# A change to a kernel

A Trainium2 kernel in Tile for eight cores. Each change is traced through the code before it is run; then its result is given, and at the end why.

## The reference

~~~python
import numpy as np
import jax
import jax.numpy as jnp
def _softmax(x, axis=-1):
    return jax.nn.softmax(x, axis=axis)
def _gelu(x):
    return jax.nn.gelu(x, approximate=True)
def _silu(x):
    return jax.nn.silu(x)
def _sigmoid(x):
    return jax.nn.sigmoid(x)
def _layernorm(x, axis=-1, eps=1e-05):
    m = jnp.mean(x, axis=axis, keepdims=True)
    v = jnp.var(x, axis=axis, keepdims=True)
    return (x - m) / jnp.sqrt(v + eps)
def _scatter_add(tgt, idx, src, axis=0):
    return tgt.at[idx].add(src)
def _segment_sum(src, seg, n):
    return jax.ops.segment_sum(src, seg, n)
kernel_name = 'mk_flamingo_gated_d1_seqx_r4_2f8323'
def setup_float32(seed: int=0):
    np.random.seed(seed)
    _w = jnp.asarray
    def _rec_inputs():
        import jax
        import jax.numpy as jnp
        _rk = jax.random.key(0)
        x = -7.109e-05 + 0.9999 * jax.random.normal(jax.random.fold_in(_rk, 1), (16, 128, 1024), jnp.float32)
        _lenS = 128 - jax.random.randint(jax.random.fold_in(_rk, 7), (16,), 0, max(1, 128 // 4) + 1, jnp.int32)
        _lenS2 = 128 - jax.random.randint(jax.random.fold_in(_rk, 8), (16,), 0, max(1, 128 // 4) + 1, jnp.int32)
        _ctx_4096P = jax.random.normal(jax.random.fold_in(_rk, 11), (16, 16, 1024), jnp.float32)
        _ctx_4096c = jax.random.dirichlet(jax.random.fold_in(_rk, 511), 0.3 * jnp.ones((16,), jnp.float32), (16, 128))
        _ctx_4096t = jnp.einsum('bsk,bkd->bsd', _ctx_4096c, _ctx_4096P)
        _ctx_4096t = _ctx_4096t * jax.lax.rsqrt(jnp.mean(jnp.square(_ctx_4096t)) + 1e-12) * 0.953939
        ctx_4096 = -2.6191e-05 + 0.999952 * (_ctx_4096t + 0.3 * jax.random.normal(jax.random.fold_in(_rk, 611), (16, 128, 1024), jnp.float32))
        _g = jax.random.normal(jax.random.fold_in(_rk, 9001), (2, 1), jnp.float32)
        _g = jnp.sign(_g) * jnp.maximum(jnp.abs(_g), 1.0) + (_g == 0) * 1.0
        g_xattn = _g[0]
        g_ffn = _g[1]
        return (x, ctx_4096, g_xattn, g_ffn)
    x, ctx_4096, g_xattn, g_ffn = _rec_inputs()
    def _L0_xattn_setup():
        import jax, jax.numpy as jnp
        import numpy as np
        TEXT_DIM = 1024
        FEATURE_DIM = 1024
        def _xavier_uniform(key, shape):
            fan_in, fan_out = (shape[1], shape[0])
            limit = float(np.sqrt(6.0 / (fan_in + fan_out)))
            return jax.random.uniform(key, shape, jnp.float32, -limit, limit)
        key = jax.random.key(0)
        k1, k2, k3, k4 = jax.random.split(key, 4)
        text = jax.random.normal(k1, (8, 512, TEXT_DIM), jnp.float32)
        features = jax.random.normal(k2, (8, 144, FEATURE_DIM), jnp.float32)
        Wq = _xavier_uniform(k3, (FEATURE_DIM, TEXT_DIM))
        bq = jnp.zeros((FEATURE_DIM,), jnp.float32)
        Wk = _xavier_uniform(k4, (FEATURE_DIM, FEATURE_DIM))
        bk = jnp.zeros((FEATURE_DIM,), jnp.float32)
        return {'text': text, 'features': features, 'Wq': Wq, 'bq': bq, 'Wk': Wk, 'bk': bk}
    _L0_xattn_all = _L0_xattn_setup()
    _L0_xattn_in = {k: v for k, v in _L0_xattn_all.items() if k in ('Wq', 'bq', 'Wk', 'bk')}
    del _L0_xattn_all
    def _L0_ffn_setup():
        import jax, jax.numpy as jnp
        import numpy as np
        IN_F = 1024
        OUT_F = 1024
        RANK = 8
        NUM_EXPERTS = 64
        TOP_K = 16
        ROUTER_DIM = 16
        ALPHA = 32
        SCALING = ALPHA / TOP_K
        BOTTLENECK = NUM_EXPERTS * RANK
        key = jax.random.key(0)
        ks = jax.random.split(key, 5)
        x = jax.random.normal(ks[0], (4, 1024, IN_F), dtype=jnp.float32)
        bound_a = float(np.sqrt(6.0 / IN_F))
        A_w = jax.random.uniform(ks[1], (BOTTLENECK, IN_F), jnp.float32, -bound_a, bound_a)
        B_w = jax.random.normal(ks[2], (OUT_F, BOTTLENECK), dtype=jnp.float32) * 0.02
        Wq_w = jax.random.normal(ks[3], (ROUTER_DIM, IN_F), dtype=jnp.float32) * 0.02
        keys = jax.random.normal(ks[4], (NUM_EXPERTS, ROUTER_DIM), dtype=jnp.float32) * 0.01
        return {'x': x, 'A_w': A_w, 'B_w': B_w, 'Wq_w': Wq_w, 'keys': keys}
    _L0_ffn_all = _L0_ffn_setup()
    _L0_ffn_in = {k: v for k, v in _L0_ffn_all.items() if k in ('A_w', 'B_w', 'Wq_w', 'keys')}
    del _L0_ffn_all
    return {'x': x, 'ctx_4096': ctx_4096, 'g_xattn': g_xattn, 'g_ffn': g_ffn, 'L0_xattn_Wq': _L0_xattn_in['Wq'], 'L0_xattn_bq': _L0_xattn_in['bq'], 'L0_xattn_Wk': _L0_xattn_in['Wk'], 'L0_xattn_bk': _L0_xattn_in['bk'], 'L0_ffn_A_w': _L0_ffn_in['A_w'], 'L0_ffn_B_w': _L0_ffn_in['B_w'], 'L0_ffn_Wq_w': _L0_ffn_in['Wq_w'], 'L0_ffn_keys': _L0_ffn_in['keys']}
def reference_float32(x, ctx_4096, g_xattn, g_ffn, L0_xattn_Wq, L0_xattn_bq, L0_xattn_Wk, L0_xattn_bk, L0_ffn_A_w, L0_ffn_B_w, L0_ffn_Wq_w, L0_ffn_keys):
    import jax
    import jax.numpy as jnp
    def _L0_xattn_ref(text, features, Wq, bq, Wk, bk):
        import jax, jax.numpy as jnp
        import numpy as np
        TEXT_DIM = 1024
        FEATURE_DIM = 1024
        def _xavier_uniform(key, shape):
            fan_in, fan_out = (shape[1], shape[0])
            limit = float(np.sqrt(6.0 / (fan_in + fan_out)))
            return jax.random.uniform(key, shape, jnp.float32, -limit, limit)
        Q = jnp.einsum('btx,dx->btd', text, Wq) + bq
        K = jnp.einsum('bpx,dx->bpd', features, Wk) + bk
        scale = 1.0 / jnp.sqrt(jnp.asarray(K.shape[-1], K.dtype))
        scores = jnp.einsum('btd,bpd->btp', Q, K) * scale
        attn = jax.nn.softmax(scores, axis=-1)
        attended = jnp.einsum('btp,bpd->btd', attn, features)
        return attended
    def _L0_ffn_ref(x, A_w, B_w, Wq_w, keys):
        import jax, jax.numpy as jnp
        import numpy as np
        IN_F = 1024
        OUT_F = 1024
        RANK = 8
        NUM_EXPERTS = 64
        TOP_K = 16
        ROUTER_DIM = 16
        ALPHA = 32
        SCALING = ALPHA / TOP_K
        BOTTLENECK = NUM_EXPERTS * RANK
        q = jnp.einsum('bsd,rd->bsr', x, Wq_w)
        scores = jnp.einsum('bsr,er->bse', q, keys)
        top_vals, top_idx = jax.lax.top_k(scores, TOP_K)
        top_w = jax.nn.softmax(top_vals, axis=-1)
        gate = jnp.sum(jax.nn.one_hot(top_idx, NUM_EXPERTS, dtype=top_w.dtype) * top_w[..., None], axis=-2)
        z = jnp.einsum('bsd,nd->bsn', x, A_w)
        z = z.reshape(*z.shape[:-1], NUM_EXPERTS, RANK)
        z_gated = (z * gate[..., None]).reshape(*z.shape[:-2], BOTTLENECK)
        out = jnp.einsum('bsn,on->bso', z_gated, B_w) * SCALING
        return out
    x = x + jnp.tanh(g_xattn[0]) * _L0_xattn_ref(_layernorm(x, axis=-1), ctx_4096, L0_xattn_Wq, L0_xattn_bq, L0_xattn_Wk, L0_xattn_bk)
    x = x + jnp.tanh(g_ffn[0]) * _L0_ffn_ref(_layernorm(x, axis=-1), L0_ffn_A_w, L0_ffn_B_w, L0_ffn_Wq_w, L0_ffn_keys)
    return x
_drawn_inputs = setup_float32
def setup_float32(seed=0):
    import zlib
    import numpy as np
    out = dict(_drawn_inputs(seed))
    spreads = {'L0_xattn_bq': (0.0, 0.52), 'L0_xattn_bk': (0.0, 0.8)}
    factors = {}
    for name, (base, spread) in spreads.items():
        noise = np.random.default_rng([zlib.crc32(name.encode()), seed]).standard_normal(out[name].shape)
        drawn = base * np.exp(spread * noise) if base else spread * noise
        out[name] = jnp.asarray(drawn.astype(out[name].dtype))
    for name, factor in factors.items():
        out[name] = (out[name] * factor).astype(out[name].dtype)
    return out
def setup_inputs():
    return {k: jnp.asarray(v).astype(jnp.bfloat16) for k, v in setup_float32(0).items()}
def reference(**inputs):
    out = reference_float32(**{k: v.astype(jnp.float32) for k, v in inputs.items()})
    return jax.tree.map(lambda v: v.astype(jnp.bfloat16), out)
~~~

## The kernel

This version passes the check below.

~~~python
import concourse.bass as bass
from concourse import mybir
from concourse.libnrt import (
    PhysicalAddress,
    get_dma_mask_from_physical,
    logical_to_physical_core_id,
)
from concourse.masks import make_identity
BF = mybir.dt.bfloat16
F32 = mybir.dt.float32
AF = mybir.ActivationFunctionType
OP = mybir.AluOpType
AX = mybir.AxisListType
EPS = 1e-5
NEG = -3.0e38
ALL8 = ("core_a", "core_b", "hbm")
def input_shard_spec():
    return {
        "x": (ALL8, None, None),
        "ctx_4096": (ALL8, None, None),
        "L0_xattn_Wq": (None, ("core_a", "core_b")),
        "L0_xattn_Wk": (None, "hbm"),
        "L0_ffn_A_w": (ALL8, None),
        "L0_ffn_B_w": (ALL8, None),
    }
def _to_rank0(arm):
    rank = arm.logical % 8
    me = int(arm) % 128
    dst = logical_to_physical_core_id(arm.logical - rank, arm.node_id_4, trn_type="TRN2")
    pa = PhysicalAddress.from_phys(dst)
    return rank, pa, get_dma_mask_from_physical(me, dst)
def kernel(tc, ins, outs):
    nc = tc.nc
    x, ctx = ins["x"], ins["ctx_4096"]
    Wq, Wk = ins["L0_xattn_Wq"], ins["L0_xattn_Wk"]
    bq = ins["L0_xattn_bq"]
    A, B = ins["L0_ffn_A_w"], ins["L0_ffn_B_w"]
    Wr, keys = ins["L0_ffn_Wq_w"], ins["L0_ffn_keys"]
    gx, gf = ins["g_xattn"], ins["g_ffn"]
    out = outs[0]
    GROUPS = [list(range(8))]
    RUNS = [((1, 3), (3, 6), (6, 8)), ((1, 6), (6, 8)), ((1, 3), (3, 6), (6, 8)), ((1, 3), (3, 6), (6, 8))]
    with (
        tc.sbuf_pool(name="main", bufs=1) as sb,
        tc.sbuf_pool(name="work", bufs=2) as wk,
        tc.psum_pool(name="ps", bufs=4) as ps,
        tc.psum_pool(name="acc", bufs=1) as pacc,
    ):
        mall = [sb.tile([128, 8, 514], BF, name=f"mall{c}") for c in range(2)]
        wall_a = sb.tile([128, 8, 512], BF, name="wall_a")
        wall_b = sb.tile([128, 8, 512], BF, name="wall_b")
        gat = [
            [sb.tile([128, hi - lo, 512], BF, name=f"gat{p}_{lo}") for lo, hi in RUNS[p]] for p in range(4)
        ]
        wq_sb = sb.tile([128, 8, 256], BF, name="wq_sb")
        wk_sb = [sb.tile([128, 8, 256], BF, name=f"wk_sb{c}") for c in range(2)]
        bq_sb = sb.tile([128, 8], BF, name="bq_sb")
        xs = [sb.tile([128, 1024], BF, name=f"xs{b}") for b in range(2)]
        cs = [sb.tile([128, 1024], BF, name=f"cs{b}") for b in range(2)]
        a_sb = sb.tile([64, 1024], BF, name="a_sb")
        b_sb = sb.tile([128, 512], BF, name="b_sb")
        wr_sb = sb.tile([16, 1024], BF, name="wr_sb")
        key_sb = sb.tile([64, 16], BF, name="key_sb")
        g_sb = sb.tile([128, 2], BF, name="g_sb")
        wq_v = Wq.rearrange("(p k) c -> p k c", k=8)
        wk_v = Wk.rearrange("(p k) c -> p k c", k=8)
        for i in range(2):
            ks = slice(4 * i, 4 * i + 4)
            nc.sync.dma_start(wk_sb[0][:, ks, :], wk_v[:, ks, 0:256])
            nc.scalar.dma_start(wq_sb[:, ks, :], wq_v[:, ks, :])
        nc.scalar.dma_start(bq_sb[:], bq.rearrange("(p k) -> p k", k=8))
        nc.sync.dma_start(xs[0][:], x[0])
        nc.scalar.dma_start(wr_sb[:], Wr[:, :])
        nc.scalar.dma_start(key_sb[:], keys[:, :])
        nc.scalar.dma_start(xs[1][:], x[1])
        nc.sync.dma_start(wk_sb[1][:], wk_v[:, :, 256:512])
        nc.scalar.preload_act_table_set("natural_log_exp_and_others")
        warm = sb.tile([128, 512], BF, name="warm")
        nc.vector.memset(warm[:], 0.0)
        eps_t = sb.tile([128, 1], F32, name="eps_t")
        nc.vector.memset(eps_t[:], EPS)
        ident = sb.tile([128, 128], BF, name="ident")
        make_identity(nc, ident[:])
        x2p = [[pacc.tile([128, 512], F32, name=f"x2_{b}{h}") for h in range(2)] for b in range(2)]
        with tc.collective(
            replica_groups=GROUPS,
            shared_outs=[t[:] for t in (*mall, wall_a, wall_b, *(t for g in gat for t in g))],
            sems=15,
        ) as cc:
            s_m, s_wa, s_wb = cc.sems[0:2], cc.sems[2], cc.sems[3]
            s_g = [cc.sems[4:7], cc.sems[7:9], cc.sems[9:12], cc.sems[12:15]]
            def keep_warm(n, pw=None):
                pw = pw or ps.tile([128, 512], F32, name="pw", tag="ps")
                for _ in range(n):
                    nc.tensor.matmul(pw[:], warm[:, 0:128], warm[:], start=True, stop=True)
            def m_mm(c, k0, k1):
                for k in range(k0, k1):
                    for i in range(2):
                        nc.tensor.matmul(
                            x2p[c][i][:, 0:256], wq_sb[:, k, i * 128 : (i + 1) * 128], wk_sb[c][:, k, :],
                            start=(k == 0), stop=(k == 7),
                        )
            def m_send(c):
                mine = sb.tile([128, 514], BF, name=f"mine{c}")
                pm = x2p[c]
                pu = ps.tile([128, 2], F32, name=f"pu{c}", tag="ps")
                for y in range(2):
                    for k in range(8):
                        nc.tensor.matmul(
                            pu[:, y : y + 1], wk_sb[c][:, k, y * 128 : (y + 1) * 128], bq_sb[:, k : k + 1],
                            start=(k == 0), stop=(k == 7),
                        )
                if c:
                    nc.vector.tensor_copy(mine[:, 0:256], pm[0][:, 0:256])
                else:
                    nc.scalar.copy(mine[:, 0:256], pm[0][:, 0:256])
                nc.scalar.copy(mine[:, 256:512], pm[1][:, 0:256])
                nc.scalar.mul(mine[:, 512:514], pu[:], 1.0 / 32)
                inc = cc.remote_dma_broadcast_einops(mall[c][:], mine[:], remote_sem=s_m[c], repeat="R p f -> S p R f")
                cc.wait_inc(s_m[c], inc, acquire=[mall[c][:]])
            xnT = sb.tile([128, 8, 2, 128], BF, name="xnT")
            rstd1 = [sb.tile([128, 1], F32, name=f"rstd1_{b}") for b in range(2)]
            h1 = [sb.tile([128, 1], F32, name=f"hl_{b}") for b in range(2)]
            st1 = [sb.tile([128, 2, 6], F32, name=f"st{b}") for b in range(2)]
            mv1 = [sb.tile([128, 2], F32, name=f"mv{b}") for b in range(2)]
            xn = [sb.tile([128, 1024], BF, name=f"xn{b}") for b in range(2)]
            def ln1_stats(b, h):
                nc.vector.bn_stats(st1[b][:, h, :], xs[b][:, h * 512 : (h + 1) * 512])
            def ln1_rstd(b):
                nc.vector.bn_aggr(mv1[b][:], st1[b][:].rearrange("p a b -> p (a b)"))
                ln = wk.tile([128, 1], F32, name="ln")
                nc.scalar.activation(ln[:], mv1[b][:, 1:2], AF.Ln, bias=eps_t[:])
                nc.scalar.activation(rstd1[b][:], ln[:], AF.Exp, scale=-0.5)
                nc.scalar.mul(h1[b][:], ln[:], 0.5)
            def ln1_xn(b):
                nc.vector.tensor_scalar(xn[b][:], xs[b][:], mv1[b][:, 0:1], rstd1[b][:], OP.subtract, OP.mult)
            def xn_trans(b):
                px = [ps.tile([128, 4, 128], BF, name=f"px{j}", tag="ps") for j in range(2)]
                for k in range(8):
                    nc.tensor.transpose(px[k // 4][:, k % 4, :], xn[b][:, k * 128 : (k + 1) * 128], ident[:])
                nc.vector.tensor_copy(xnT[:, 0:4, b, :], px[0][:])
                nc.scalar.copy(xnT[:, 4:8, b, :], px[1][:])
            wm_a = sb.tile([128, 512], BF, name="wm_a")
            wm_b = sb.tile([128, 512], BF, name="wm_b")
            asum = sb.tile([64, 1], F32, name="asum")
            ac = sb.tile([64, 1024], BF, name="ac")
            def a_center():
                nc.scalar.activation(ac[:], a_sb[:], AF.Identity, accum_out=asum[:])
                nc.vector.tensor_scalar(asum[:], asum[:], 1.0 / 1024, None, OP.mult)
                nc.vector.tensor_scalar(ac[:], a_sb[:], asum[:], None, OP.subtract)
            def a_share():
                pa = ps.tile([128, 8, 64], BF, name="pa", tag="ps")
                for k in range(8):
                    nc.tensor.transpose(pa[:, k, :], ac[:, k * 128 : (k + 1) * 128], ident[:64, :64])
                nc.vector.tensor_copy(wm_a[:], pa[:].rearrange("p k n -> p (k n)"))
                inc = cc.remote_dma_broadcast_einops(wall_a[:], wm_a[:], remote_sem=s_wa, repeat="R p f -> S p R f")
                cc.wait_inc(s_wa, inc, acquire=[wall_a[:]])
            def b_share():
                pb = ps.tile([128, 4, 128], BF, name="pb", tag="ps")
                for k in range(4):
                    nc.tensor.transpose(pb[:, k, :], b_sb[:, k * 128 : (k + 1) * 128], ident[:])
                nc.scalar.copy(wm_b[:], pb[:].rearrange("p k n -> p (k n)"))
            def b_send():
                inc = cc.remote_dma_broadcast_einops(wall_b[:], wm_b[:], remote_sem=s_wb, repeat="R p f -> S p R f")
                cc.wait_inc(s_wb, inc, acquire=[wall_b[:]])
            gT = sb.tile([128, 8, 256], BF, name="gT")
            uf = [sb.tile([128, 2, 2], F32, name=f"uf{c}") for c in range(2)]
            flip, spare = [0], [0]
            def g_tile(h, yy, b, act=None):
                c, y2 = divmod(yy, 2)
                if b and not c:
                    spare[0] ^= 1
                    pg = x2p[1][spare[0]][:, 0:128]
                else:
                    pg = ps.tile([128, 128], F32, name="pg", tag="ps")[:]
                for k in range(8):
                    ab, i = divmod(k, 2)
                    c0 = i * 256 + y2 * 128
                    nc.tensor.matmul(
                        pg, mall[c][:, ab * 2 + h, c0 : c0 + 128], xnT[:, k, b, :],
                        start=(k == 0), stop=(k == 7),
                    )
                dst = gT[:, h * 4 + yy, b * 128 : (b + 1) * 128]
                flip[0] ^= 1
                if act is not None:
                    flip[0] = act
                if flip[0]:
                    nc.scalar.activation(dst, pg, AF.Identity, bias=uf[c][:, h, y2 : y2 + 1], scale=1.0 / 32)
                else:
                    nc.vector.tensor_scalar(dst, pg, 1.0 / 32, uf[c][:, h, y2 : y2 + 1], OP.mult, OP.add)
            T = [dict(), dict()]
            cT = sb.tile([128, 8, 2, 128], BF, name="cT")
            def c_trans(b):
                T[b]["pc"] = pc = [ps.tile([128, 4, 128], BF, name=f"pc{j}", tag="ps") for j in range(2)]
                for k in range(8):
                    nc.tensor.transpose(pc[k // 4][:, k % 4, :], cs[b][:, k * 128 : (k + 1) * 128], ident[:])
            def c_evac(b):
                nc.vector.tensor_copy(cT[:, 0:4, b, :], T[b]["pc"][0][:])
                nc.scalar.copy(cT[:, 4:8, b, :], T[b]["pc"][1][:])
            tg = sb.tile([128, 2], F32, name="tg")
            tgr = [sb.tile([128, 1], F32, name=f"tgr{b}") for b in range(2)]
            def gates():
                neg1 = sb.tile([128, 2], F32, name="neg1")
                nc.gpsimd.memset(neg1[:], -1.0)
                nc.gpsimd.tensor_scalar(tg[:], g_sb[:], 40.0, None, OP.min)
                nc.scalar.activation(tg[:], tg[:], AF.Exp, scale=2.0)
                nc.gpsimd.tensor_scalar(tg[:], tg[:], 1.0, None, OP.add)
                nc.gpsimd.tensor_tensor(tg[:], tg[:], neg1[:], OP.pow)
                nc.gpsimd.tensor_scalar(tg[:], tg[:], -2.0, 1.0, OP.mult, OP.add)
                for b in range(2):
                    nc.gpsimd.tensor_scalar(tgr[b][:], tg[:, 0:1], rstd1[b][:], None, OP.mult)
                nc.gpsimd.tensor_scalar(tg[:, 1:2], tg[:, 1:2], 2.0, None, OP.mult)
            rsum = sb.tile([16, 1], F32, name="rsum")
            wrc = sb.tile([16, 1024], BF, name="wrc")
            keyT = sb.tile([16, 64], BF, name="keyT")
            wrT = sb.tile([128, 8, 64], BF, name="wrT")
            def router_sum():
                nc.scalar.activation(wrc[:], wr_sb[:], AF.Identity, accum_out=rsum[:])
            def router_weights():
                nc.vector.tensor_scalar(rsum[:], rsum[:], 1.0 / 1024, None, OP.mult)
                nc.vector.tensor_scalar(wrc[:], wr_sb[:], rsum[:], None, OP.subtract)
            def router_keys():
                pk = ps.tile([16, 64], BF, name="pk", tag="ps")
                nc.tensor.transpose(pk[:], key_sb[:], ident[:64, :64])
                nc.vector.tensor_copy(keyT[:], pk[:])
            def router_weights_mm():
                pr = ps.tile([128, 8, 64], F32, name="pr", tag="ps")
                for k in range(8):
                    nc.tensor.matmul(pr[:, k, :], wrc[:, k * 128 : (k + 1) * 128], keyT[:], start=True, stop=True)
                nc.scalar.copy(wrT[:], pr[:])
            def scores(b):
                d = T[b]
                d["pS"] = pS = ps.tile([128, 128], F32, name="pS", tag="ps")
                for n, k in enumerate((0, 4, 1, 5, 2, 6, 3, 7)):
                    nc.tensor.matmul(
                        pS[:], gT[:, k, b * 128 : (b + 1) * 128], cT[:, k, b, :], start=(n == 0), stop=(n == 7)
                    )
            def row_max(b):
                T[b]["nmx"] = nmx = wk.tile([128, 1], F32, name="nmx")
                nc.vector.reduce_max(nmx[:], T[b]["pS"][:], axis=AX.X, negate=True)
            def softmax(b):
                d = T[b]
                nmx = d["nmx"]
                P = wk.tile([128, 128], F32, name="P")
                rs = wk.tile([128, 1], F32, name="rs")
                nc.scalar.activation(P[:], d["pS"][:], AF.Exp, bias=nmx[:], accum_out=rs[:])
                ri = wk.tile([128, 1], F32, name="ri")
                nc.vector.reciprocal(ri[:], rs[:])
                d["Pn"] = Pn = [wk.tile([128, 128], BF, name=f"Pn{j}") for j in range(2)]
                for j in (b, 1 - b):
                    nc.vector.tensor_scalar(Pn[j][:], P[:], ri[:], tg[:, 0:1] if j else tgr[b][:], OP.mult, OP.mult)
            def x_part(b):
                for h in range(2):
                    nc.tensor.matmul(
                        x2p[b][h][:], ident[:], xs[b][:, h * 512 : (h + 1) * 512],
                        start=True, stop=False, skip_group_check=True,
                    )
            def p_trans(b):
                d = T[b]
                d["PT"] = PT = [wk.tile([128, 128], BF, name=f"PT{j}") for j in range(2)]
                for j in (b, 1 - b):
                    pT = ps.tile([128, 128], BF, name="pT", tag="ps")
                    nc.tensor.transpose(pT[:], d["Pn"][j][:], ident[:])
                    if b:
                        nc.vector.tensor_copy(PT[j][:], pT[:])
                    else:
                        nc.scalar.copy(PT[j][:], pT[:])
            def y_mm(b):
                d = T[b]
                d["yT"] = yT = wk.tile([128, 8, 128], BF, name="yT")
                for h in range(2):
                    pt = ps.tile([128, 4, 128], F32, name="pt", tag="ps")
                    for k in range(4):
                        c0 = (h * 4 + k) * 128
                        if h or b:
                            nc.tensor.matmul(pt[:, k, :], ident[:], xnT[:, h * 4 + k, b, :], start=True, stop=False)
                        nc.tensor.matmul(pt[:, k, :], cs[b][:, c0 : c0 + 128], d["PT"][0][:], start=not (h or b), stop=True)
                    hs = slice(h * 4, h * 4 + 4)
                    if h or b:
                        nc.scalar.copy(yT[:, hs, :], pt[:])
                    else:
                        nc.vector.tensor_tensor(yT[:, hs, :], pt[:], xnT[:, hs, b, :], OP.add)
            def x2_mm(b):
                for h in range(2):
                    nc.tensor.matmul(
                        x2p[b][h][:], T[b]["PT"][1][:], cs[b][:, h * 512 : (h + 1) * 512],
                        start=False, stop=True, skip_group_check=True,
                    )
            def stats2(b):
                d = T[b]
                st2 = wk.tile([128, 2, 6], F32, name="st2")
                for h in range(2):
                    nc.vector.bn_stats(st2[:, h, :], x2p[b][h][:])
                mv2 = wk.tile([128, 2], F32, name="mv2")
                ln2 = wk.tile([128, 1], F32, name="ln2")
                d["f"] = f = wk.tile([128, 1], F32, name="f")
                nc.vector.bn_aggr(mv2[:], st2[:].rearrange("p a b -> p (a b)"))
                nc.scalar.activation(ln2[:], mv2[:, 1:2], AF.Ln, bias=eps_t[:])
                nc.scalar.activation(f[:], ln2[:], AF.Exp, scale=-0.5, bias=h1[b][:])
            def ctx_router():
                pC = ps.tile([128, 64], F32, name="pC", tag="ps")
                for k in range(8):
                    nc.tensor.matmul(pC[:], cT[:, k, 1, :], wrT[:, k, :], start=(k == 0), stop=(k == 7))
                T[1]["cr"] = cr = sb.tile([128, 64], BF, name="cr")
                nc.vector.tensor_copy(cr[:], pC[:])
            def x_router():
                T[1]["pR"] = pR = x2p[0][0][:, 0:64]
                for k in range(8):
                    nc.tensor.matmul(
                        pR, xnT[:, k, 1, :], wrT[:, k, :], start=(k == 0), stop=False, skip_group_check=True
                    )
            def p_router():
                nc.tensor.matmul(
                    T[1]["pR"], T[1]["PT"][0][:], T[1]["cr"][:], start=False, stop=True, skip_group_check=True
                )
            def router_mm(b):
                d = T[b]
                pR = ps.tile([128, 64], F32, name="pR", tag="ps")[:]
                d["pR"] = pR
                for k in range(8):
                    nc.tensor.matmul(pR, d["yT"][:, k, :], wrT[:, k, :], start=(k == 0), stop=(k == 7))
            def top16(b):
                d = T[b]
                pR, f = d["pR"], d["f"]
                m8 = wk.tile([128, 2, 8], F32, name="m8")
                r2 = wk.tile([128, 64], F32, name="r2")
                d["r3"] = r3 = wk.tile([128, 64], F32, name="r3")
                d["nb"] = nb = wk.tile([128, 1], F32, name="nb")
                nc.vector.max(m8[:, 0, :], pR)
                nc.vector.match_replace(r2[:], m8[:, 0, :], pR, NEG)
                nc.vector.max(m8[:, 1, :], r2[:])
                nc.vector.match_replace(r3[:], m8[:, 1, :], r2[:], NEG)
                nc.vector.tensor_scalar(nb[:], m8[:, 0, 0:1], f[:], -1.0, OP.mult, OP.mult)
            def zmm(b):
                d = T[b]
                d["pz"] = pz = ps.tile([128, 64, 8], F32, name="pz", tag="ps")
                for e0 in (0, 4):
                    for k in range(8):
                        nc.tensor.matmul(
                            pz[:, e0 * 8 : e0 * 8 + 32, :].rearrange("p e r -> p (e r)"),
                            d["yT"][:, k, :], wall_a[:, e0 : e0 + 4, k * 64 : (k + 1) * 64],
                            start=(k == 0), stop=(k == 7),
                        )
            def gate(b):
                d = T[b]
                f = d["f"]
                f2 = wk.tile([128, 1], F32, name="f2")
                e = wk.tile([128, 64], F32, name="e")
                nc.scalar.activation(e[:], d["pR"], AF.Exp, bias=d["nb"][:], scale=f[:])
                nc.scalar.mul(f2[:], f[:], tg[:, 1:2])
                ge = wk.tile([128, 64], F32, name="ge")
                gs = wk.tile([128, 1], F32, name="gs")
                nc.vector.scalar_tensor_tensor(ge[:], d["r3"][:], -1.0e38, e[:], OP.is_lt, OP.mult, accum_out=gs[:])
                ge2 = wk.tile([128, 64], F32, name="ge2")
                nc.scalar.mul(ge2[:], ge[:], f2[:])
                gi = wk.tile([128, 1], F32, name="gi")
                nc.vector.reciprocal(gi[:], gs[:])
                d["zg"] = zg = [wk.tile([128, 32, 8], BF, name=f"zg{j}") for j in range(2)]
                for j in range(2):
                    es = slice(32 * j, 32 * j + 32)
                    nc.vector.scalar_tensor_tensor(
                        zg[j][:], d["pz"][:, es, :], gi[:],
                        ge2[:, es].unsqueeze(2).to_broadcast([128, 32, 8]), OP.mult, OP.mult,
                    )
            def gate_trans(b):
                d = T[b]
                d["zT"] = zT = [wk.tile([128, 2, 128], BF, name=f"zT{j}") for j in range(2)]
                for j in range(2):
                    pq = ps.tile([128, 2, 128], BF, name="pq", tag="ps")
                    zf = d["zg"][j][:].rearrange("p e r -> p (e r)")
                    for k in range(2):
                        nc.tensor.transpose(pq[:, k, :], zf[:, k * 128 : (k + 1) * 128], ident[:])
                    if j:
                        nc.vector.tensor_copy(zT[j][:], pq[:])
                    else:
                        nc.scalar.copy(zT[j][:], pq[:])
            def out_mm(b, h, k0=0, k1=4):
                d = T[b]
                for k in range(k0, k1):
                    nc.tensor.matmul(
                        x2p[b][h][:], d["zT"][k // 2][:, k % 2, :],
                        wall_b[:, 4 * h : 4 * h + 4, k * 128 : (k + 1) * 128],
                        start=False, stop=(k == 3), skip_group_check=True,
                    )
            def send(b, h):
                d, p = T[b], 2 * b + h
                r = sb.tile([128, 512], BF, name=f"res{p}")
                d[f"res{h}"] = r
                if h:
                    nc.vector.tensor_copy(r[:], x2p[b][h][:])
                else:
                    nc.scalar.copy(r[:], x2p[b][h][:])
                for arm in tc.SwitchCoreId([mybir.EngineType.Pool]):
                    rank, pa_, mask = _to_rank0(arm)
                    if rank:
                        g = next(i for i, (lo, hi) in enumerate(RUNS[p]) if lo <= rank < hi)
                        cc.remote_dma(
                            gat[p][g][:, rank - RUNS[p][g][0], :], r[:], remote_sem=s_g[p][g],
                            pid=pa_.pnc, routing_id=pa_.rid, dma_engine_mask=mask,
                        )
                    else:
                        for (lo, hi), sem, t in zip(RUNS[p], s_g[p], gat[p]):
                            total = 0
                            for q in range(lo, hi):
                                src = logical_to_physical_core_id(arm.logical + q, arm.node_id_4, trn_type="TRN2")
                                total += bin(get_dma_mask_from_physical(src, int(arm) % 128)).count("1")
                            cc.wait_inc(sem, total, acquire=[t[:]])
            ov = out.rearrange("(r b) t d -> b t r d", b=2)
            def store(b, h):
                p, hs = 2 * b + h, slice(h * 512, (h + 1) * 512)
                nc.sync.dma_start(out[b][:, hs], T[b][f"res{h}"][:])
                for (lo, hi), t in zip(RUNS[p], gat[p]):
                    nc.sync.dma_start(ov[b, :, lo:hi, hs], t[:], cond=(pid == 0), bounds_check="skip_entire_dma")
            L0 = ((0, 0), (1, 0), (0, 1), (1, 1))
            L1 = ((0, 2), (1, 2), (0, 3), (1, 3))
            with tc.manual_schedule():
                keep_warm(7)
                m_mm(0, 0, 8)
                ln1_stats(0, 0)
                ln1_stats(0, 1)
                m_send(0)
                nc.gpsimd.memset(a_sb[0:1, 0:1], 0.0)
                nc.gpsimd.memset(b_sb[0:1, 0:1], 0.0)
                nc.sync.dma_start(a_sb[:], A[:, :])
                nc.sync.dma_start(b_sb[:], B[:, :])
                nc.sync.dma_start(g_sb[:, 0:1], gx[:].partition_broadcast(128))
                nc.sync.dma_start(g_sb[:, 1:2], gf[:].partition_broadcast(128))
                pid = nc.sync.partition_id()
                ln1_rstd(0)
                router_sum()
                ln1_xn(0)
                ln1_stats(1, 0)
                m_mm(1, 0, 6)
                xn_trans(0)
                ln1_stats(1, 1)
                m_mm(1, 6, 8)
                m_send(1)
                for b in range(2):
                    nc.gpsimd.memset(cs[b][0:1, 0:1], 0.0)
                    nc.sync.dma_start(cs[b][:], ctx[b])
                ln1_rstd(1)
                router_weights()
                ln1_xn(1)
                router_keys()
                nc.vector.tensor_copy(uf[0][:], mall[0][:, 0:2, 512:514])
                g_tile(*L0[0], 0, 0)
                a_center()
                g_tile(*L0[1], 0, 1)
                xn_trans(1)
                gates()
                g_tile(*L0[2], 0, 1)
                router_weights_mm()
                g_tile(*L0[3], 0, 1)
                a_share()
                g_tile(*L0[0], 1, 1)
                nc.vector.tensor_copy(uf[1][:], mall[1][:, 0:2, 512:514])
                g_tile(*L1[0], 0, 0)
                b_share()
                b_send()
                g_tile(*L1[1], 0, 1)
                c_trans(0)
                c_evac(0)
                g_tile(*L1[2], 0, 1)
                g_tile(*L1[3], 0, 0)
                g_tile(*L0[1], 1, 1)
                scores(0)
                row_max(0)
                softmax(0)
                x_part(0)
                g_tile(*L0[2], 1, 1)
                g_tile(*L0[3], 1, 1)
                p_trans(0)
                c_trans(1)
                y_mm(0)
                c_evac(1)
                x2_mm(0)
                router_mm(0)
                stats2(0)
                top16(0)
                zmm(0)
                gate(0)
                g_tile(*L1[0], 1, 1)
                g_tile(*L1[1], 1, 1)
                x_part(1)
                g_tile(*L1[2], 1, 1)
                gate_trans(0)
                g_tile(*L1[3], 1, 1)
                ctx_router()
                scores(1)
                row_max(1)
                softmax(1)
                out_mm(0, 0)
                send(0, 0)
                store(0, 0)
                out_mm(0, 1, 0, 2)
                p_trans(1)
                x_router()
                x2_mm(1)
                p_router()
                y_mm(1)
                stats2(1)
                out_mm(0, 1, 2, 4)
                zmm(1)
                top16(1)
                send(0, 1)
                store(0, 1)
                gate(1)
                gate_trans(1)
                out_mm(1, 0)
                send(1, 0)
                out_mm(1, 1)
                send(1, 1)
                store(1, 0)
                store(1, 1)
~~~

## The check

Each version is built for the chip and then run in the instruction-level simulator with its race detector on. The run must end, and the outputs must be finite and agree with the reference within bounds. A version can fail by a data race, a semaphore race, a deadlock, NaN or inf, wrong values, a read of memory that it has not written, or a refusal by the build. The simulator fills memory that was never written with NaN and refuses most reads of bytes that still belong to an earlier tile. Tile gives a tile its slot at its first write; tiles of one tag take their slots in the order in which the code first writes them, while other ready work may be reordered; a deadlock over slots is found when the kernel is built.

## Change 1, to the kernel above

~~~diff
--- before.py
+++ after.py
@@ -39,7 +39,7 @@
     gx, gf = ins["g_xattn"], ins["g_ffn"]
     out = outs[0]
     GROUPS = [list(range(8))]
-    RUNS = [((1, 3), (3, 6), (6, 8)), ((1, 6), (6, 8)), ((1, 3), (3, 6), (6, 8)), ((1, 3), (3, 6), (6, 8))]
+    RUNS = [((1, 3), (3, 6), (6, 8)), ((1, 3), (3, 6), (6, 8)), ((1, 3), (3, 6), (6, 8)), ((1, 3), (3, 6), (6, 8))]
     with (
         tc.sbuf_pool(name="main", bufs=1) as sb,
         tc.sbuf_pool(name="work", bufs=2) as wk,
@@ -85,10 +85,10 @@
         with tc.collective(
             replica_groups=GROUPS,
             shared_outs=[t[:] for t in (*mall, wall_a, wall_b, *(t for g in gat for t in g))],
-            sems=15,
+            sems=16,
         ) as cc:
             s_m, s_wa, s_wb = cc.sems[0:2], cc.sems[2], cc.sems[3]
-            s_g = [cc.sems[4:7], cc.sems[7:9], cc.sems[9:12], cc.sems[12:15]]
+            s_g = [cc.sems[4 + 3 * p : 7 + 3 * p] for p in range(4)]
             def keep_warm(n, pw=None):
                 pw = pw or ps.tile([128, 512], F32, name="pw", tag="ps")
                 for _ in range(n):
@@ -165,12 +165,11 @@
                 cc.wait_inc(s_wb, inc, acquire=[wall_b[:]])
             gT = sb.tile([128, 8, 256], BF, name="gT")
             uf = [sb.tile([128, 2, 2], F32, name=f"uf{c}") for c in range(2)]
-            flip, spare = [0], [0]
-            def g_tile(h, yy, b, act=None):
+            flip = [0]
+            def g_tile(h, yy, b, act=None, bank=None):
                 c, y2 = divmod(yy, 2)
-                if b and not c:
-                    spare[0] ^= 1
-                    pg = x2p[1][spare[0]][:, 0:128]
+                if bank is not None:
+                    pg = x2p[1][bank][:, 0:128]
                 else:
                     pg = ps.tile([128, 128], F32, name="pg", tag="ps")[:]
                 for k in range(8):
@@ -241,7 +240,7 @@
             def softmax(b):
                 d = T[b]
                 nmx = d["nmx"]
-                P = wk.tile([128, 128], F32, name="P")
+                P = wk.tile([128, 128], BF, name="P")
                 rs = wk.tile([128, 1], F32, name="rs")
                 nc.scalar.activation(P[:], d["pS"][:], AF.Exp, bias=nmx[:], accum_out=rs[:])
                 ri = wk.tile([128, 1], F32, name="ri")
@@ -249,12 +248,13 @@
                 d["Pn"] = Pn = [wk.tile([128, 128], BF, name=f"Pn{j}") for j in range(2)]
                 for j in (b, 1 - b):
                     nc.vector.tensor_scalar(Pn[j][:], P[:], ri[:], tg[:, 0:1] if j else tgr[b][:], OP.mult, OP.mult)
-            def x_part(b):
-                for h in range(2):
-                    nc.tensor.matmul(
-                        x2p[b][h][:], ident[:], xs[b][:, h * 512 : (h + 1) * 512],
-                        start=True, stop=False, skip_group_check=True,
-                    )
+            def x_part(b, h, eng):
+                copy = nc.scalar.copy if eng == "act" else nc.vector.tensor_copy
+                copy(x2p[b][h][:], xs[b][:, h * 512 : (h + 1) * 512])
+            def xn_part(h):
+                pt = ps.tile([128, 4, 128], F32, name="pt", tag="ps")
+                T[1][f"pt{h}"] = pt
+                nc.vector.tensor_copy(pt[:], xnT[:, h * 4 : h * 4 + 4, 1, :])
             def p_trans(b):
                 d = T[b]
                 d["PT"] = PT = [wk.tile([128, 128], BF, name=f"PT{j}") for j in range(2)]
@@ -269,12 +269,15 @@
                 d = T[b]
                 d["yT"] = yT = wk.tile([128, 8, 128], BF, name="yT")
                 for h in range(2):
-                    pt = ps.tile([128, 4, 128], F32, name="pt", tag="ps")
+                    pt = d[f"pt{h}"] if b else ps.tile([128, 4, 128], F32, name="pt", tag="ps")
                     for k in range(4):
                         c0 = (h * 4 + k) * 128
-                        if h or b:
+                        if h and not b:
                             nc.tensor.matmul(pt[:, k, :], ident[:], xnT[:, h * 4 + k, b, :], start=True, stop=False)
-                        nc.tensor.matmul(pt[:, k, :], cs[b][:, c0 : c0 + 128], d["PT"][0][:], start=not (h or b), stop=True)
+                        nc.tensor.matmul(
+                            pt[:, k, :], cs[b][:, c0 : c0 + 128], d["PT"][0][:],
+                            start=not (h or b), stop=True, skip_group_check=bool(b),
+                        )
                     hs = slice(h * 4, h * 4 + 4)
                     if h or b:
                         nc.scalar.copy(yT[:, hs, :], pt[:])
@@ -451,9 +454,11 @@
                 g_tile(*L0[2], 0, 1)
                 router_weights_mm()
                 g_tile(*L0[3], 0, 1)
+                x_part(0, 0, "dve")
                 a_share()
-                g_tile(*L0[0], 1, 1)
+                g_tile(*L0[0], 1, 1, 0)
                 nc.vector.tensor_copy(uf[1][:], mall[1][:, 0:2, 512:514])
+                x_part(0, 1, "dve")
                 g_tile(*L1[0], 0, 0)
                 b_share()
                 b_send()
@@ -462,15 +467,15 @@
                 c_evac(0)
                 g_tile(*L1[2], 0, 1)
                 g_tile(*L1[3], 0, 0)
-                g_tile(*L0[1], 1, 1)
+                g_tile(*L0[1], 1, 1, 1)
                 scores(0)
                 row_max(0)
                 softmax(0)
-                x_part(0)
-                g_tile(*L0[2], 1, 1)
-                g_tile(*L0[3], 1, 1)
+                g_tile(*L0[2], 1, 1, 0)
+                g_tile(*L0[3], 1, 1, 1)
                 p_trans(0)
                 c_trans(1)
+                x_part(1, 0, "dve")
                 y_mm(0)
                 c_evac(1)
                 x2_mm(0)
@@ -481,25 +486,28 @@
                 gate(0)
                 g_tile(*L1[0], 1, 1)
                 g_tile(*L1[1], 1, 1)
-                x_part(1)
                 g_tile(*L1[2], 1, 1)
+                g_tile(*L1[3], 1, 1, 1)
                 gate_trans(0)
-                g_tile(*L1[3], 1, 1)
                 ctx_router()
                 scores(1)
+                xn_part(0)
                 row_max(1)
+                xn_part(1)
+                x_part(1, 1, "act")
                 softmax(1)
                 out_mm(0, 0)
                 send(0, 0)
                 store(0, 0)
                 out_mm(0, 1, 0, 2)
                 p_trans(1)
+                out_mm(0, 1, 2, 3)
+                x2_mm(1)
+                y_mm(1)
                 x_router()
-                x2_mm(1)
                 p_router()
-                y_mm(1)
                 stats2(1)
-                out_mm(0, 1, 2, 4)
+                out_mm(0, 1, 3, 4)
                 zmm(1)
                 top16(1)
                 send(0, 1)
~~~

### Trace

1. The diff, hunk by hunk.
- `RUNS[1]`: two runs become three, so `gat[1]` becomes three tiles of 2, 3 and 2 ranks.
- `sems=16`; `s_g` becomes four slices of three semaphores.
- `g_tile`: the alternating `spare` is replaced by an explicit `bank`, which picks `x2p[1][bank][:, 0:128]`; otherwise a `ps` slot is used.
- `P` becomes BF.
- `x_part(b, h, eng)`: an identity matmul with `start=True` becomes a VectorE or ScalarE copy into `x2p[b][h]`, 512 columns.
- `xn_part(h)`: a new VectorE copy of `xnT` into a `ps` tile, stored as `T[1]["pt0"]` and `T[1]["pt1"]`.
- `y_mm`: for b=1 the tile comes from `xn_part`, the identity matmuls are gone, and the cs matmul has `start=False`.
- Schedule: the `x_part` calls move earlier, batch-0 `g_tile` calls get banks, `out_mm(0, 1)` is cut 0-2, 2-3, 3-4, and `x2_mm(1)`/`y_mm(1)` precede `x_router`.

2. Semaphores. `s_g[p] = cc.sems[4 + 3 * p : 7 + 3 * p]` gives 4:7, 7:10, 10:13, 13:16. The slices are disjoint and the last index is 15, inside 16. In `send`, a rank from 1 to 7 finds its run: rank 3 gives g=1, row 0; rank 7 gives g=2, row 1 of `hi - lo` = 2. The waits on rank 0 sum over the same `lo..hi`, with one semaphore per run. The `store` loop zips `RUNS[p]` with `gat[p]`, three each. `gat[1]` still holds 7 x 512 columns, so space does not change. This closes.

3. `P` in BF. The activation writes bf16 to SBUF while `rs` stays F32 through `accum_out`. The result was already rounded to bf16 in `Pn`; one extra rounding is about 2^-9 relative. Operand legality holds, since it is SBUF to SBUF.

4. `g_tile` banks. Is a bank overwritten while it holds a seed? For `x2p[1][0]` the trips are `g_tile(*L0[0], 1, 1, 0)` and `g_tile(*L0[2], 1, 1, 0)`, then `x_part(1, 0, "dve")`. For `x2p[1][1]` they are L0[1], L0[3] and then `g_tile(*L1[3], 1, 1, 1)`, followed by `x_part(1, 1, "act")`. No matmul falls between a seed and `x2_mm(1)` in the same bank. Each evacuation is ordered before the next writer by Tile's dependencies. The data is not overwritten by a `g_tile`; whether the seeds are added is the next question.

5. `x_part(0, h)`: VectorE writes fp32 to PSUM, legal for a 4-byte dtype. Later `x2_mm(0)` issues
`nc.tensor.matmul(x2p[b][h][:], ..., start=False, stop=True, skip_group_check=True)` over 512 columns. Are the written bits set in all 512 columns at that time? The Trainium skill's PSUM page says that VectorE and ScalarE writes neither set nor clear the bits, and that a matmul without the first flag overwrites where the bit is clear.
The earlier TensorE writers of `x2p[0][0]` and `x2p[0][1]` are in `m_mm(0, 0, 8)`: `x2p[c][i][:, 0:256]` with `start=(k == 0)`. At k=0 the start clears the bits of the whole 2 KiB bank, all 512 fp32 columns, then sets columns 0-255. For k=1 to 7 only 0-255 are touched. No other matmul writes these banks before `x2_mm(0)`: `keep_warm(7)` has no `pw` argument and takes a `ps` tile, and banked `g_tile` calls touch only `x2p[1]`.
So at `x2_mm(0)` columns 0-255 add attended to x, while columns 256-511 overwrite the seed. In both halves h=0 and h=1, x is lost in output columns 256-511 and 768-1023.

6. Could a state left before the kernel set the bits in 256-511? The skill says that they are all set after `nrt_init`. The start at k=0 of `m_mm` comes after that and clears the whole bank, so the initial state does not matter under this rule.

7. Batch 1. The last start in `x2p[1][0]` before its use is `g_tile(*L0[2], 1, 1, 0)`, and in `x2p[1][1]` it is `g_tile(*L1[3], 1, 1, 1)`. Each clears the bank and sets columns 0-127 only. Then `x2_mm(1)` adds in 0-127 and overwrites 128-511. Three quarters of each half loses x.

8. `xn_part` and `y_mm(1)`. `pt` takes a `ps` slot; its bits come from the previous holder. The four holders written just before are the two `pq` tiles, `pC` and `pS`. `pq` comes from bf16 transposes, which clear the bank's bits and, as measured in the skill, set none on their outputs. `pC` leaves 64 columns set, `pS` 128. Even if older `pg` tiles are the holders, they leave 128 set. None covers all 512 columns, so `start=not (h or b)` = False overwrites most of the seeded `xnT`. The matmuls at k=1, 2 and 3 reach columns 128-511. `yT` for batch 1 then lacks its normalised-x part in those columns, and `zmm(1)` is wrong too.

9. Deadlock over `ps` slots. From `gate_trans(0)` the first writes run pq, pq, pC, pS, pt0, pt1, pT, pT, pz, pq, pq. pt0 and pt1 reuse slots of evacuated tiles; the two `pT` need `pC` (freed by the `cr` copy) and `pS` (freed by `softmax(1)`), or a slot already free. `out_mm` and `x2_mm` need no slot. `y_mm(1)` frees pt0 and pt1 through the ScalarE copies. Each release depends on earlier work, so no cycle appears.

10. Reads before writes. `T[1]["pt0"]` is set before `y_mm(1)`; `xnT[:, :, 1, :]` is written by `xn_trans(1)` well before. `xs[0]` is loaded long before `x_part(0, 0)`. `x_part(0, 0, "dve")` follows the `mine` copies out of `x2p[0]`, a WAR that Tile orders. `x_router` starts a group in `x2p[0][0]` after `send(0, 0)` has read it.
The split of `out_mm(0, 1)` keeps k=0, 1, 2, 3 once each, with stop at k=3. These close.

11. Size of the error. `stats2(0)` reads `x2p[0][h][:]`, so the second rstd is taken with half of x missing. `send(0, 0)` copies the same bank into the output. x has about unit spread and is the residual of the reference, `x = x + jnp.tanh(g_xattn[0]) * ...`; leaving it out of half of one batch's columns and three quarters of the other's is far above rounding. The values stay finite, because every overwritten element holds a matmul result: no NaN appears.

12. Weighing. The new semaphores, bank choices, slots and operand types hold. The certain fault is the engine-written seed in `x2p`, whose bits `m_mm` cleared and set only in columns 0-255; it does not depend on the schedule. The `xn_part` seed fails by the same rule, as do the `x2p[1]` banks. `skip_group_check` removes the group check on these matmuls, so that check should not stop them. The forecast is a run that ends with finite but wrong outputs.

Verdict before the run: it gives wrong values (chance of passing: 7 in 100).

### Result

The version gave wrong values.

~~~text
AssertionError: relative error 7.277781e-01 > 2e-2
assert 0.727778114366204 < 0.02
~~~

## Trying a fix

Steps 5, 7 and 8 found it: the 0.7278 against 2e-2 is the seeds of `x_part` and `xn_part` overwritten where written bits are clear. A repair can set all 512 columns' bits before each copy; a zero matmul from `warm` beside each copy covers all six seeds.

~~~diff
--- before.py
+++ after.py
@@ -250,8 +250,15 @@
                     nc.vector.tensor_scalar(Pn[j][:], P[:], ri[:], tg[:, 0:1] if j else tgr[b][:], OP.mult, OP.mult)
             def x_part(b, h, eng):
+                nc.tensor.matmul(
+                    x2p[b][h][:], warm[:, 0:128], warm[:], start=True, stop=True, skip_group_check=True
+                )
                 copy = nc.scalar.copy if eng == "act" else nc.vector.tensor_copy
                 copy(x2p[b][h][:], xs[b][:, h * 512 : (h + 1) * 512])
             def xn_part(h):
                 pt = ps.tile([128, 4, 128], F32, name="pt", tag="ps")
+                nc.tensor.matmul(
+                    pt[:].rearrange("p a b -> p (a b)"), warm[:, 0:128], warm[:],
+                    start=True, stop=True, skip_group_check=True,
+                )
                 T[1][f"pt{h}"] = pt
                 nc.vector.tensor_copy(pt[:], xnT[:, h * 4 : h * 4 + 4, 1, :])
~~~

Each zero matmul covers 128 partitions and 512 columns, so every bit is set; the copy leaves the bits alone, and `x2_mm`, `out_mm` and `y_mm(1)` then add. No start follows in a seeded bank before its use. The first write of `pt` moves to TensorE, whose slot waits on evacuations of earlier tiles, so no cycle arises. What remains is rounding through the bf16 `P` and a fault hidden so far; both look small. Chance of passing: 88 in 100.

The patched version passed the check.

The run confirms that a zero matmul over all 512 columns before each copy cures the fault in `x_part` and `xn_part`; the patched version was not run on a chip. It gives up part of the change: TensorE again writes each of the six seeded banks over all 512 columns with `start=True`, in `pt` by one matmul where `y_mm(1)` had four of 128 columns, and each copy waits for it. The two hunks passed together, so neither is proven alone.

## Why change 1 failed

The deciding rule is on the Trainium skill's PSUM page: VectorE and ScalarE writes do not set the written bits, and a matmul without the first flag overwrites where the bit is clear. Before the change the identity matmuls with `start=True` set the bits of the very columns that they seeded. A chip would be harmed too, since the measured trn2 rule is the same; not run there.

The trace in hindsight. The forecast of the trace was right, by the right cause. Step 5 decided it, following the bits from `m_mm` to `x2_mm(0)`; step 7 carried it to `x2p[1]` and step 8 to `xn_part`. Step 1 has two slips that change nothing later: the `g_tile` calls that get banks are those of batch 1, not batch 0 (`g_tile(*L0[0], 1, 1, 0)` passes b=1), and `x_part(1, 1, "act")` moves later, behind `xn_part(1)`, while the other `x_part` calls move earlier. The "SBUF to SBUF" of step 3 holds only for the `tensor_scalar` that reads `P`: the activation that writes `P` reads `pS` in PSUM, which is legal too. The patched version keeps the engine copies, bf16 `P`, the banks and the new schedule, so its pass bears out that none of these alone breaks the bounds. The runs do not separate the shares of the `x_part` and `xn_part` seeds in the error. Step 8 rested partly on a guess about which earlier tile held each slot, though it covered the `pg` alternative.

To carry over. When an engine copy replaces the `start=True` matmul that seeds a PSUM accumulation, find the last TensorE write that cleared that bank's bits, and list the columns whose bits it and the matmuls after it set. A seed other than zero is added only in columns of the later `start=False` matmul whose bit is set; in its columns whose bit is clear it is overwritten.
